# A change to a kernel

A Trainium2 kernel in raw Bass. Each change is traced through the code before it is run; then its result is given, and at the end why.

## The inputs

From the reference program:

~~~python
kernel_name = 'mk_perceiver_d1_seqx_r4_047d55'
~~~

The reference program's inputs, by name, type and shape:

~~~text
x: float32 [2, 64, 512]
ctx_2048: float32 [2, 1024, 512]
mask_BxSxS2_ff0: float32 [2, 64, 1024]
L0_xattn_wq: float32 [512, 512]
L0_xattn_bq: float32 [512]
L0_xattn_wk: float32 [512, 512]
L0_xattn_bk: float32 [512]
L0_xattn_wv: float32 [512, 512]
L0_xattn_bv: float32 [512]
L0_xattn_wo: float32 [512, 512]
L0_xattn_bo: float32 [512]
L0_attn_Wkd: float32 [128, 512]
L0_attn_bkd: float32 [128]
L0_attn_Wqd: float32 [384, 512]
L0_attn_bqd: float32 [384]
L0_attn_Wku: float32 [2048, 128]
L0_attn_bku: float32 [2048]
L0_attn_Wvu: float32 [2048, 128]
L0_attn_bvu: float32 [2048]
L0_attn_Wqu: float32 [2048, 384]
L0_attn_bqu: float32 [2048]
L0_attn_Wkr: float32 [1024, 512]
L0_attn_bkr: float32 [1024]
L0_attn_Wqr: float32 [1024, 384]
L0_attn_bqr: float32 [1024]
L0_attn_Wo: float32 [512, 2048]
L0_attn_bo: float32 [512]
L0_ffn_gate_w: float32 [16, 512]
L0_ffn_gate_b: float32 [16]
L0_ffn_w1_shared: float32 [512, 352]
L0_ffn_w2_shared: float32 [352, 512]
L0_ffn_w3_shared: float32 [512, 352]
L0_ffn_w1_routed: float32 [16, 512, 352]
L0_ffn_w2_routed: float32 [16, 352, 512]
L0_ffn_w3_routed: float32 [16, 512, 352]
~~~

## The kernel

This version passes the check below. Parts that the changes do not touch are left out, as marked.

~~~python
from contextlib import ExitStack
import concourse.bass as bass
from concourse import mybir
F32 = mybir.dt.float32
F32R = mybir.dt.float32r
BF16 = mybir.dt.bfloat16
ALU = mybir.AluOpType
ACT = mybir.ActivationFunctionType
AX = mybir.AxisListType
P = 128
B, S, D = 2, 64, 512
KEYS = 1024
KT = D // P
XH, XD = 16, 32
NPAIR = XH // 2
H, DH, DR = 16, 128, 64
DQ = 384
QT = DQ // P
HG = 4
NE, TOPK, FH = 16, 4, 352
FT = 3
FP = FT * P
CH = 512
ITEM = 2048
RAW = 3
ERAW = 4
# ... lines 27 to 31 left out
W13 = 2 * KT * FH
W2 = FT * D
def build(nc, a, out):
    ctx = ExitStack()
    with ctx:
        def sb(name, shape, dt=F32):
            return ctx.enter_context(nc.sbuf_tensor(name, shape, dt))
        def sem(name):
            return ctx.enter_context(nc.semaphore(name))
        raw = sb("raw", [P, RAW, ITEM])
        area = sb("area", [P, 17408])
        hl = sb("hl", [P, 2 * (W13 + W2) * 2], F32R)
# ... lines 44 to 51 left out
        EW = W13 + W2
        raws = raw[:, :, :].rearrange("p r n -> p (r n)")
        slots = [area[:, EW * i:EW * (i + 1)] for i in range(3)] + [raws[:, 0:EW]]
        eraw13 = [t[:, 0:W13] for t in slots]
        eraw2 = [t[:, W13:EW] for t in slots]
        qT = area[:, 9216:11264].rearrange("p (h t) -> p h t", h=H)
        kT = area[:, 11264:13312].rearrange("p (h t) -> p h t", h=H)
        vm = area[:, 13312:15360].rearrange("p (h d) -> p h d", h=H)
        krn = area[:, 15360:16384]
        qrn = area[:, 16384:17408]
        def pair(base):
            return [hl[:, base:base + ITEM], hl[:, base + ITEM:base + 2 * ITEM]]
# ... lines 64 to 71 stand in the diff
        ob = sb("ob", [P, D])
        yT = [sb("yTh", [P, KT, P], F32R), sb("yTl", [P, KT, P], F32R)]
        cT = [sb("cTh", [P, KT, P], F32R), sb("cTl", [P, KT, P], F32R)]
# ... lines 75 to 78 left out
        qrT = [qd[:, 1024:2048].rearrange("p (j t) -> p j t", j=8), qrn.rearrange("p (j t) -> p j t", j=8)]
# ... lines 80 to 83 left out
        bias_a = sb("bias_a", [P, D])
        bias_b = sb("bias_b", [P, D])
        swrow = sb("swrow", [P, D])
        rope = sb("rope", [P, 2, DR])
        ident = sb("ident", [P, P])
# ... lines 89 to 99 left out
        small = sb("small", [P, 64])
# ... lines 101 to 113 left out
        vv = [mask[:, 0:FH], mask[:, 512:512 + FH]]
        h3 = [qd[:, 0:FP], qd[:, 512:512 + FP]]
        hT = [t[:, 0:FT, :] for t in cT]
        proj = [ctx.enter_context(nc.psum_tensor(f"proj{i}", [P, 512], F32)) for i in range(2)]
        sps = ctx.enter_context(nc.psum_tensor("sps", [P, 1024], F32))
        tps = [ctx.enter_context(nc.psum_tensor(f"tps{i}", [P, 512], F32)) for i in range(2)]
        pvp = ctx.enter_context(nc.psum_tensor("pvp", [P, 512], F32))
        misc = ctx.enter_context(nc.psum_tensor("misc", [P, 512], F32))
# ... lines 122 to 133 stand in the diff
        consts = sem("consts")
        dve = sem("dve_step")
        ropek_step, up_nat, up_t = sem("rope_k_step"), sem("up_staged"), sem("up_t_mm")
# ... lines 137 to 143 stand in the diff
        q_mm, q_ready, qT_mm, qd_ready = sem("q_mm"), sem("q_ready"), sem("qT_mm"), sem("qd_ready")
        proj_mm, k_out, v_out = sem("proj_mm"), sem("k_out"), sem("v_out")
        s_mm, s_red, nm_ready, e_done = sem("scores_mm"), sem("scores_reduced"), sem("neg_max"), sem("exp_done")
        t_mm, pt_a, pt_d, pv_mm, o_done = sem("t_mm"), sem("pt_act"), sem("pt_dve"), sem("pv_mm"), sem("o_done")
        y_ready, yT_mm, yTh_r, yTl_r = sem("y_ready"), sem("yT_mm"), sem("yTh_ready"), sem("yTl_ready")
        down_mm, down_r, cT_mm, cTh_r, cTl_r = sem("down_mm"), sem("down_ready"), sem("cT_mm"), sem("cTh_ready"), sem("cTl_ready")
        kr_mm, krn_r, kr_roped, krT_mm, krT_r = sem("kr_mm"), sem("krn_ready"), sem("kr_roped"), sem("krT_mm"), sem("krT_ready")
        qr_mm, qr_roped, qrT_mm, qrT_r = sem("qr_mm"), sem("qr_roped"), sem("qrT_mm"), sem("qrT_ready")
        up_mm, up_out, vu_mm, vu_out = sem("up_mm"), sem("up_out"), sem("vu_mm"), sem("vu_out")
        ms_mm, mmax, mneg, me_done, mp_r = sem("mla_scores_mm"), sem("mla_max"), sem("mla_neg_max"), sem("mla_exp"), sem("mla_probs")
        qr_zero2 = sem("qr_zero_odd")
        mt_mm, mt_r, ma_mm, ma_hi, ma_lo = sem("mla_pT_mm"), sem("mla_pT"), sem("mla_attn_mm"), sem("mla_attn_hi"), sem("mla_attn_lo")
        wo_mm = sem("wo_mm")
        yT32, gate_mm, gate_e, padded = sem("yT_f32"), sem("gate_mm"), sem("gate_exp"), sem("h3_padded")
        pad_ready, tri_ready, qr_zero = sem("pad_ready"), sem("tri_ready"), sem("qr_zero")
        e13_in = [sem(f"e13_in{g}") for g in range(ERAW)]
        e2_in = [sem(f"e2_in{g}") for g in range(ERAW)]
        f_hi13, f_lo13, f_hi2, f_lo2 = sem("f_hi13"), sem("f_lo13"), sem("f_hi2"), sem("f_lo2")
        f_h1, f_h2, f_h1c, f_v, f_silu, f_h3 = sem("f_h1_mm"), sem("f_h2_mm"), sem("f_h1_copied"), sem("f_product"), sem("f_silu"), sem("f_h3")
        f_t, f_thi, f_tlo, f_out = sem("f_t_mm"), sem("f_t_hi"), sem("f_t_lo"), sem("f_out_mm")
        res_ready, out_done = sem("result_ready"), sem("out_done")
        stream = [(a["wk"], ITEM), (a["ctx"][0], ITEM), (a["wv"], ITEM)] + [(a["ctx"][c], ITEM) for c in (1, 2, 3)]
        N_X = len(stream)
        stream += [(a["wd"], ITEM)] + [(a["wkr"][j], ITEM) for j in range(2)] + [(a["wku"], ITEM)]
        stream = stream[:-1] + [(a["wqr"][j], QT * 512) for j in range(2)] + [(a["wku"], ITEM), (a["wvu"], ITEM)]
# ... lines 169 to 173 left out
        WD_Q, WKR_Q, WQR_Q, WKU_Q, WVU_Q, WQU_Q, WOM_Q = 6, 7, 9, 11, 12, 13, 17
# ... lines 175 to 191 left out
        def rows(v):
            return v.partition_broadcast(P)
# ... lines 194 to 196 left out
        def _(sp):
            def item(q):
                if q >= RAW:
                    sp.wait_ge(lo_done, q - RAW + 1)
                sp.dma_start(raw[:, q % RAW, 0:stream[q][1]], stream[q][0]).then_inc(raw_in[q % RAW], 16)
# ... lines 202 to 218 left out
            sp.dma_start(bkT[:, :], a["bkT"]).then_inc(bk_in, 16)
            sp.dma_start(wq_raw, a["wq"]).then_inc(wq_in, 16)
            item(3)
            sp.dma_start(bias_a[:, :], rows(a["bq"])).then_inc(bq_in, 16)
# ... lines 223 to 227 left out
            sp.dma_start(bias_b[:, :], rows(a["bv"])).then_inc(bv_in, 16)
            sp.dma_start(hbias[:, :, :], a["hbias"]).then_inc(small_in, 16)
            sp.dma_start(gw[:, :, :], a["gw"]).then_inc(small_in, 16)
            sp.dma_start(gb[:, :], rows(a["gb"])).then_inc(small_in, 16)
            sp.dma_start(rope[:, :, :], a["rope"]).then_inc(small_in, 16)
            for q in range(6, 13):
# ... lines 234 to 244 stand in the diff
            sp.wait_ge(pad_ready, 4)
            expert(3, a["w1r"][2], a["w3r"][2], a["w2r"][2])
            with sp.Fori(0, (NE - ERAW) // 4) as i:
# ... lines 248 to 253 left out
        def rotate(nceng, eng, t, b, step, base, done):
            tv = t.rearrange("p (h r) -> p h r", h=H)
            bv = b.rearrange("p (h r) -> p h r", h=H)
            half = DR // 2
            nceng.tensor_tensor(bv[:, :, 0:half], tv[:, :, half:DR],
                                rope[:, 1:2, 0:half].to_broadcast([P, H, half]), ALU.mult).then_inc(step, 1)
# ... lines 260 to 266 left out
        def _(gp):
# ... lines 268 to 288 left out
            gp.wait_ge(consts, 10)
            gp.wait_ge(q_ready, 1)
            gp.dma_start(bias_a[:, :], rows(a["bo"])).then_inc(bo_in, 16)
# ... lines 292 to 297 stand in the diff
            gp.wait_ge(pad_ready, 2)
            gp.wait_ge(xq_ready, 2)
            gp.dma_start(bias_b[:, :], rows(a["bd"])).then_inc(bd_in, 16)
            gp.wait_ge(q_mm, 2)
# ... lines 302 to 309 stand in the diff
            rotate(nc.gpsimd, gp, krn, qd[:, 0:1024], ropek_step, 0, kr_roped)
            gp.wait_ge(qrn_r, 2)
            rotate(nc.gpsimd, gp, qrn, qd[:, 1024:2048], ropeq_step, 0, qr_roped)
# ... lines 313 to 318 stand in the diff
            gp.wait_ge(pad_ready, 3)
            nc.gpsimd.memset(tri, 1.0).then_inc(tri_ready, 1)
            gp.wait_ge(tri_ready, 1)
            gp.affine_select(out=tri, in_=tri, compare_op=ALU.is_gt, fill=0.0, base=0,
                             pattern=[[1, NE], [-1, NE]], channel_multiplier=0).then_inc(tri_ready, 1)
            gp.wait_ge(lo_done, len(stream))
            gp.wait_ge(tri_ready, 2)
            nc.gpsimd.memset(eraw2[3][96:P, 2 * D:3 * D], 0.0).then_inc(pad_ready, 1)
            gp.wait_ge(pad_ready, 4)
            inverse_deviation(2)
            def lo2(n, g, s):
                gp.wait_ge(f_hi2, n + 1)
                nc.gpsimd.tensor_tensor(e2[g][1], eraw2[s], e2[g][0], ALU.subtract).then_inc(f_lo2, 1)
# ... lines 332 to 339 left out
        def _(act):
            def copy(o, i):
                return nc.scalar.activation(o, i, ACT.Copy)
# ... lines 343 to 346 left out
            def hi(q):
                w = stream[q][1]
                act.wait_ge(raw_in[q % RAW], 16 * (q // RAW + 1))
                slot_free(q)
                copy(where[q][0][:, 0:w], raw[:, q % RAW, 0:w]).then_inc(hi_done, 1)
            def k_evac(n):
                _, c, g = parts[n]
                act.wait_ge(proj_mm, n + 1)
                nc.scalar.activation(kbuf[:, g, (c % 2) * CH:(c % 2 + 1) * CH], proj[n % 2][:, :], ACT.Identity,
                                     bias=bkT[:, g:g + 1]).then_inc(k_out, 1)
            ks = [n for n, p in enumerate(parts) if p[0] == "K"]
            for h in range(2):
                for q in range(2):
                    c = slice(h * ITEM // 2, (h + 1) * ITEM // 2)
# ... lines 361 to 370 stand in the diff
                    copy(dst[:, 2 * k2:2 * k2 + 2, :].rearrange("p k n -> p (k n)"), tps[k2][:, :].bitcast(BF16)).then_inc(wT_ready, 1)
            hi(4)
            for n in ks[4:8]:
                k_evac(n)
# ... lines 375 to 377 left out
            def exp_pair(w):
                act.wait_ge(nm_ready, w + 1)
                s = sbuf[:, w % 3, :]
                nc.scalar.activation(s, s, ACT.Exp, bias=nmax[:, 16 + w:17 + w], accum_out=rsum[:, w:w + 1]).then_inc(e_done, 1)
            def pt_evac(w):
                act.wait_ge(t_mm, 2 * w + 1)
                if w >= 2:
                    act.wait_ge(pv_mm, w - 1)
                copy(ptbuf[:, w % 2, 0:512], tps[0][:, :]).then_inc(pt_a, 1)
            kq = list(ks[8:])
            for u in range(NPAIR):
                exp_pair(u)
                if u >= 2:
                    pt_evac(u - 2)
# ... lines 392 to 404 stand in the diff
            def yT_hi(n):
# ... lines 406 to 447 stand in the diff
                    t = pg[g][:, P * i:P * (i + 1)]
                    nc.scalar.activation(t, t, ACT.Exp, bias=mst[:, 16 + HG * g + i:17 + HG * g + i], scale=M_SCALE,
                                         accum_out=mst[:, 32 + HG * g + i:33 + HG * g + i]).then_inc(me_done, 1)
            def latent_pT(g):
# ... lines 452 to 454 left out
                copy(ptg[g % 2], ptp[g % 2]).then_inc(mt_r, 1)
            def attn_hi(g):
                act.wait_ge(ma_mm, g + 1)
                for i in range(HG):
                    h = HG * g + i
                    nc.scalar.activation(attnT[0][:, h, :], proj[g % 2][:, P * i:P * (i + 1)], ACT.Identity,
# ... lines 461 to 466 stand in the diff
            latent_pT(1)
            latent_exp(3)
            attn_hi(1)
# ... lines 470 to 477 stand in the diff
                    if not isinstance(n, int) or n >= 2:
                        act.wait_ge(f_h2, n - 1)
                c = slice(half * KT * FH, (half + 1) * KT * FH)
                copy(e13[g][0][:, c], eraw13[s][:, c]).then_inc(f_hi13, 1)
            def hi2(n, g, s, turn):
                act.wait_ge(e2_in[s], 32 * (turn + 1))
                if not isinstance(n, int) or n >= 2:
                    act.wait_ge(f_out, n - 1)
                copy(e2[g][0], eraw2[s]).then_inc(f_hi2, 1)
            def silu(m, g):
                act.wait_ge(f_v, m)
                nc.scalar.activation(vv[g], vv[g], ACT.Silu).then_inc(f_silu, 1)
            def t_hi(m):
                act.wait_ge(f_t, m + 1)
                copy(hT[0].rearrange("p k t -> p (k t)"), tps[0][:, 0:FP]).then_inc(f_thi, 1)
            def h1_copy(n, g, func=ACT.Copy):
                act.wait_ge(f_h1, n + 1)
# ... lines 495 to 502 stand in the diff
                t_hi(n - 1)
                if not last:
# ... lines 505 to 522 stand in the diff
                    step(4 * i + 3 + j, (3 + j) % 2, (3 + j) % ERAW, i if j == 0 else i + 1, i + 1)
            step(NE - 1, 1, 3, 3, 4)
            step(NE, 0, 0, 4, 0, last=True)
            silu(NE, 0)
            t_hi(NE)
        @block.vector
        def _(v):
            count = [0]
            def link(ins):
                count[0] += 1
                ins.then_inc(dve, 1)
                v.wait_ge(dve, count[0])
            def lo(q):
                w = stream[q][1]
                dst = where[q]
                v.wait_ge(hi_done, q + 1)
                nc.vector.tensor_tensor(dst[1][:, 0:w], raw[:, q % RAW, 0:w], dst[0][:, 0:w], ALU.subtract).then_inc(lo_done, 1)
            def v_evac(n):
                _, c, t = parts[n]
                v.wait_ge(proj_mm, n + 1)
                nc.vector.tensor_copy(vbuf[c // 2][:, (c % 2) * 4 + t, :], proj[n % 2][:, :]).then_inc(v_out, 1)
# ... lines 544 to 560 left out
            def quantise_weights(src, dst, n, loaded, done):
# ... lines 562 to 567 left out
                nc.vector.tensor_scalar(dst, src, ROUND, None, ALU.subtract).then_inc(done, 1)
            def scale_row(n):
                for t in range(4):
                    nc.vector.tensor_scalar(dg[:, t, :], ident[:, :], small[:, 16 * n + 4 + t:16 * n + 5 + t], None,
                                            ALU.mult).then_inc(diag, 1)
            def xqT_copy(n):
                v.wait_ge(xqT_mm, n + 1)
                nc.vector.tensor_copy(xqT[:, :], misc[:, 0:256].bitcast(BF16)).then_inc(xqT_ready, 1)
# ... lines 576 to 588 stand in the diff
                    v.wait_ge((hi_first, hi_done)[h], q + 1)
                    nc.vector.tensor_tensor(where[q][1][:, c], raw[:, q, c], where[q][0][:, c],
                                            ALU.subtract).then_inc((lo_first, lo_done)[h], 1)
# ... lines 592 to 600 left out
            lo(4)
            xqT_copy(0)
            v.wait_ge(consts, 6)
            scale_row(0)
            quantise_weights(wo_raw, wo_int, 1, wo_in, wo_q)
# ... lines 606 to 612 stand in the diff
            v.wait_ge(consts, 7)
            mv4 = misc[:, :].rearrange("p (g b q) -> p g b q", g=4, b=B)
            for r in range(4):
                rr = slice(XD * r, XD * (r + 1))
                for b in range(B):
                    dst = qdv[rr, b, :, :].rearrange("p (g two) q -> p g two q", two=2)[:, :, r // 2, (r % 2) * S:(r % 2 + 1) * S]
                    nc.vector.tensor_scalar(dst, mv4[rr, :, b, :], X_SCALE, None, ALU.mult).then_inc(qd_ready, 1)
            def reduce_pair(w):
                v.wait_ge(s_mm, w + 1)
                v.wait_ge((mask_in, mask1_in)[w // NPAIR], 32)
                if w >= 3:
                    v.wait_ge(t_mm, 2 * (w - 2))
                nc.vector.tensor_tensor_reduce(sbuf[:, w % 3, :], sps[:, :], mask[:, :], 1.0, -3e38, ALU.add, ALU.max,
                                               accum_out=nmax[:, w:w + 1]).then_inc(s_red, 1)
                v.wait_ge(s_red, w + 1)
                nc.vector.tensor_scalar(nmax[:, 16 + w:17 + w], nmax[:, w:w + 1], -1.0, None, ALU.mult).then_inc(nm_ready, 1)
            def pt_evac(w):
                v.wait_ge(t_mm, 2 * w + 2)
                if w >= 2:
                    v.wait_ge(pv_mm, w - 1)
                nc.vector.tensor_copy(ptbuf[:, w % 2, 512:1024], tps[1][:, :]).then_inc(pt_d, 1)
            def attend_out(b):
                v.wait_ge(e_done, (b + 1) * NPAIR)
                link(nc.vector.reciprocal(rsum[:, 16 + b * NPAIR:16 + (b + 1) * NPAIR], rsum[:, b * NPAIR:(b + 1) * NPAIR]))
                v.wait_ge(pv_mm, (b + 1) * NPAIR)
                pv4 = pvp[:, :].rearrange("p (j two d) -> p j two d", j=NPAIR, two=2)
                o4 = ob[:, :].rearrange("p (j two d) -> p j two d", j=NPAIR, two=2)
                for t in range(2):
                    rr = slice(S * t, S * (t + 1))
                    nc.vector.tensor_tensor(o4[S * b:S * (b + 1), :, t, :], pv4[rr, :, t, :],
                                            rsum[rr, 16 + b * NPAIR:16 + (b + 1) * NPAIR].unsqueeze(2).to_broadcast([S, NPAIR, XD]),
# ... lines 644 to 663 stand in the diff
            take_row(1)
            attend_out(1)
            v.wait_ge(o_done, 4)
            v.wait_ge(bv_in, 16)
# ... lines 668 to 674 stand in the diff
            def yT_lo(n):
                v.wait_ge(yTh_r, n)
                nc.vector.tensor_tensor(yT[1][:, :, :].rearrange("p k t -> p (k t)"), misc[:, :],
                                        yT[0][:, :, :].rearrange("p k t -> p (k t)"), ALU.subtract).then_inc(yTl_r, 1)
            yT_lo(1)
# ... lines 680 to 685 stand in the diff
            v.wait_ge(brope_in, 32)
            for j in range(2):
# ... lines 688 to 699 stand in the diff
                nc.vector.tensor_tensor(dst[:, 4 * j:4 * j + 4, :], tps[n % 2][:, :].rearrange("p (h t) -> p h t", h=4),
                                        hbias[:, which, 4 * j:4 * j + 4].unsqueeze(2).to_broadcast([P, 4, P]),
                                        ALU.add).then_inc(up_out, 1)
# ... lines 703 to 722 stand in the diff
                for i in range(HG):
                    c = slice(P * i, P * (i + 1))
                    nc.vector.tensor_tensor_reduce(pg[g][:, c], sgp[g][:, c], cmask[:, :], 1.0, -3e38, ALU.add, ALU.max,
                                                   accum_out=mst[:, HG * g + i:HG * g + i + 1]).then_inc(mmax, 1)
                v.wait_ge(mmax, HG * (g + 1))
                nc.vector.tensor_scalar(mst[:, 16 + HG * g:16 + HG * (g + 1)], mst[:, HG * g:HG * (g + 1)], -M_SCALE, None,
                                        ALU.mult).then_inc(mneg, 1)
            def latent_norm(g):
# ... lines 731 to 734 left out
                nc.vector.tensor_tensor(pgv, pgv, r.unsqueeze(2).to_broadcast([P, HG, P]), ALU.mult).then_inc(mp_r, 1)
            def attn_lo(g):
                v.wait_ge(ma_hi, HG * (g + 1))
                for i in range(HG):
# ... lines 739 to 774 stand in the diff
                link(nc.vector.reciprocal(lg[:, 2, :], lg[:, 1, :]))
                link(nc.vector.tensor_tensor(lg[:, 3, :], lg[:, 2, :], gb[:, :], ALU.add))
                other = lg[:, 3, :].unsqueeze(1).to_broadcast([P, NE, NE])
                own = lg[:, 3, :].unsqueeze(2).to_broadcast([P, NE, NE])
                link(nc.vector.tensor_tensor(rk[:, 0, :, :], other, own, ALU.is_gt))
                link(nc.vector.tensor_tensor(rk[:, 1, :, :], other, own, ALU.is_equal))
                v.wait_ge(tri_ready, 2)
                link(nc.vector.tensor_tensor(rk[:, 1, :, :], rk[:, 1, :, :], tri, ALU.mult))
                link(nc.vector.tensor_tensor(rk[:, 0, :, :], rk[:, 0, :, :], rk[:, 1, :, :], ALU.add))
                link(nc.vector.tensor_reduce(lg[:, 4, :], rk[:, 0, :, :], AX.X, ALU.add))
                link(nc.vector.tensor_scalar(lg[:, 5, :], lg[:, 4, :], float(TOPK), None, ALU.is_lt))
                link(nc.vector.tensor_tensor(lg[:, 4, :], lg[:, 5, :], lg[:, 3, :], ALU.mult))
                link(nc.vector.tensor_reduce(small[:, 52:53], lg[:, 4, :], AX.X, ALU.add))
                link(nc.vector.reciprocal(small[:, 53:54], small[:, 52:53]))
                link(nc.vector.tensor_scalar(probs[:, :], lg[:, 4, :], small[:, 53:54], None, ALU.mult))
            for g in range(2):
                nc.vector.memset(h3[g][:, FH:FP], 0.0).then_inc(padded, 1)
            def product(m, g, out_t, done):
                v.wait_ge(f_h1c, m + 1)
                v.wait_ge(f_h2, m + 1)
                nc.vector.tensor_tensor(out_t, h1c[g], h2p[g], ALU.mult).then_inc(done, 1)
            def weigh(m, g):
                v.wait_ge(f_silu, m)
                if not isinstance(m, int) or m >= 2:
                    v.wait_ge(f_t, m - 1)
                col = probs[:, m - 1:m] if isinstance(m, int) else probs[:, bass.ds(m - 1, 1)]
                nc.vector.tensor_scalar(h3[g][:, 0:FH], vv[g], col, None, ALU.mult).then_inc(f_h3, 1)
            def t_lo(m):
# ... lines 803 to 828 stand in the diff
            v.wait_ge(f_out, NE + 1)
            nc.vector.tensor_tensor(x[:, :], pvp[:, :], x[:, :], ALU.add).then_inc(res_ready, 1)
        @block.tensor
        def _(pe):
# ... lines 833 to 849 left out
            def part(n):
                kind, c, j = parts[n]
                slot = where[CTX_Q[c]]
                evacuated(n)
                if n == 0:
                    pe.wait_ge(lo_first, 2)
                else:
                    wait_item(CTX_Q[c])
                if kind == "V":
                    wait_item(2)
                for k in range(KT):
                    if n == 0 and k == KT // 2:
                        wait_item(1)
                    if kind == "K":
                        w = split(wk_hl, lambda t: ktile(t, k, P * j, P * (j + 1), D))
                        m = split(slot, lambda t: ktile(t, k, 0, CH, CH))
                    else:
                        w = split(slot, lambda t: ktile(t, k, P * j, P * (j + 1), CH))
                        m = split(wv_hl, lambda t: ktile(t, k, 0, D, D))
                    last = mm3(proj[n % 2][:, :], w, m, k == 0, k == KT - 1)
                last.then_inc(proj_mm, 1)
# ... lines 871 to 909 left out
            for n in range(14, 16):
                part(n)
            pe.wait_ge(q_ready, 1)
            for k in range(4):
# ... lines 914 to 921 stand in the diff
                    pe.wait_ge(s_red, w)
                for c in range(2):
                    last = nc.tensor.matmul(sps[:, CH * c:CH * (c + 1)], qdv[:, b, u, :], kbuf[:, u // 2, CH * c:CH * (c + 1)],
                                            start=True, stop=True)
                last.then_inc(s_mm, 1)
            def p_transposes(w):
                pe.wait_ge(e_done, w + 1)
                for c in range(2):
                    if w:
                        pe.wait_ge((pt_a, pt_d)[c], w)
                    for t in range(4):
                        last = nc.tensor.transpose(tps[c][:, P * t:P * (t + 1)],
                                                   sbuf[:, w % 3, CH * c + P * t:CH * c + P * (t + 1)], ident[:, :])
                    last.then_inc(t_mm, 1)
            def values(w):
                b, u = w // NPAIR, w % NPAIR
                if w == NPAIR:
                    pe.wait_ge(o_done, 2)
                pe.wait_ge(pt_a, w + 1)
                pe.wait_ge(pt_d, w + 1)
                for t in range(8):
# ... lines 943 to 951 stand in the diff
                nxt += 1
                if u >= 2:
                    p_transposes(u - 2)
                if u:
                    part(nxt)
# ... lines 957 to 975 stand in the diff
            values(2 * NPAIR - 1)
            pe.wait_ge(sw_row, 2)
# ... lines 978 to 1013 left out
            def up_transposes(n):
                pe.wait_ge(up_nat, n + 1)
                if n >= 2:
                    pe.wait_ge(up_out, n - 1)
                for t in range(4):
                    last = nc.tensor.transpose(tps[n % 2][:, P * t:P * (t + 1)], stage[n % 2][:, P * t:P * (t + 1)], ident[:, :])
                last.then_inc(up_t, 1)
            wait_item(WKU_Q)
            for j in range(4):
                if j >= 2:
                    pe.wait_ge(up_nat, j - 1)
# ... lines 1025 to 1030 left out
            for j in range(4):
                if j >= 2:
                    pe.wait_ge(vu_out, j - 1)
                last = mm3(proj[j % 2][:, :], split(cT, lambda t: t[:, 0, :]),
                           split(where[WVU_Q], lambda t: t[:, 512 * j:512 * (j + 1)]), True, True)
# ... lines 1036 to 1042 stand in the diff
                for k in range(QT):
# ... lines 1044 to 1066 stand in the diff
            def latent_scores(g):
                for i in range(HG):
                    h = HG * g + i
# ... lines 1070 to 1088 left out
            def latent_out(g):
# ... lines 1090 to 1092 left out
                for i in range(HG):
                    h = HG * g + i
                    last = mm3(wop[:, :], split(attnT, lambda t: t[:, h, :]), split(where[q], lambda t: ktile(t, i, 0, D, D)),
# ... lines 1096 to 1102 stand in the diff
            latent_values(1)
            latent_transposes(2)
            pe.wait_ge(mmax, HG * 3)
# ... lines 1106 to 1114 left out
            pe.wait_ge(yT32, 1)
# ... lines 1116 to 1145 left out
            def step(n, g, start=False):
                up(n, g, 0)
                h_transposes(n - 1, 1 - g)
                up(n, g, 1)
                down(n - 1, 1 - g, start=start)
# ... lines 1151 to 1214 left out
~~~

## The check

Each version is built for the chip and then run in the instruction-level simulator with its race detector on. The run must end, and the outputs must be finite and agree with the reference within bounds. A version can fail by a data race, a semaphore race, a deadlock, NaN or inf, wrong values, a read of memory that it has not written, or a refusal by the build. The simulator fills memory that was never written with NaN and refuses most reads of bytes that still belong to an earlier tile. The race detector takes semaphore waits and drains, with what follows from them, as order. Queue order serves between TensorE's matmuls and transposes, except in the row-tile case below; on another engine it does not order a compute instruction's write after an earlier compute instruction's read, whatever the distance. It also counts as data races, when nothing orders them, two engines on one PSUM bank and 32-partition quadrant, reads included; two matmuls from different row tiles of one tiling mode into one bank and quadrant; and two Pool instructions in which different Q7 cores both read or both write the same 16 partitions, the cores being counted from each operand's start partition. A wait on an engine's compute instruction covers its earlier compute instructions. Most reads of SBUF or PSUM bytes last written under another tensor's name are refused, padding included.

## Change 1, to the kernel above

~~~diff
--- before.py
+++ after.py
@@ -64,8 +64,10 @@
         wk_hl, wv_hl = pair(0), pair(2 * ITEM)
         ring_hl = [pair((4 + 2 * r) * ITEM) for r in range(2)]
         attnT = [t.rearrange("p (h t) -> p h t", h=H) for t in wk_hl]
-        e13 = [[hl[:, (2 * g + s) * (W13 + W2):(2 * g + s) * (W13 + W2) + W13] for s in range(2)] for g in range(2)]
-        e2 = [[hl[:, (2 * g + s) * (W13 + W2) + W13:(2 * g + s + 1) * (W13 + W2)] for s in range(2)] for g in range(2)]
+        def halves_of(g, lo_, hi_):
+            return [hl[:, (2 * (1 - g) + i) * EW + lo_:(2 * (1 - g) + i) * EW + hi_] for i in range(2)]
+        e13 = [halves_of(g, 0, W13) for g in range(2)]
+        e2 = [halves_of(g, W13, EW) for g in range(2)]
         x = sb("x", [P, D])
         y = sb("y", [P, D])
         tmp = sb("tmp", [P, D])
@@ -122,12 +124,11 @@
         up_ps = [misc[:, :], pvp[:, :]]
         sgp = [sps[:, 0:512], sps[:, 512:1024], tps[0][:, :], tps[1][:, :]]
         ptp = [misc[:, :], pvp[:, :]]
-        qrtp = [misc, pvp]
         wop = tps[0]
         h2p = [sps[:, 0:FH], sps[:, 512:512 + FH]]
         raw_in = [sem(f"raw_in{i}") for i in range(RAW)]
         hi_done, lo_done = sem("hi_done"), sem("lo_done")
-        x_second, bk_in, qrn_r, ropeq_step, f_lo13h = sem("x_second"), sem("bk_in"), sem("qrn_ready"), sem("rope_q_step"), sem("f_lo13_half")
+        x_second, x_bias, bk_in, qrn_r, ropeq_step, f_lo13h = sem("x_second"), sem("x_bias"), sem("bk_in"), sem("qrn_ready"), sem("rope_q_step"), sem("f_lo13_half")
         x_in, wq_in, wo_in, small_in, mask_in = sem("x_in"), sem("wq_in"), sem("wo_in"), sem("small_in"), sem("mask_in")
         bq_in, bv_in, brope_in = sem("bq_in"), sem("bv_in"), sem("brope_in")
         bo_in, bd_in, bom_in, mask1_in = sem("bo_in"), sem("bd_in"), sem("bom_in"), sem("mask1_in")
@@ -137,7 +138,7 @@
         first_in = [sem(f"first_in{i}") for i in range(2)]
         hi_first, lo_first = sem("hi_first"), sem("lo_first")
         stats, vareps, rstd = sem("ln_stats"), sem("ln_var_eps"), sem("ln_rstd")
-        swq_ready, wq_q, wo_q = sem("sw_ready"), sem("wq_quantised"), sem("wo_quantised")
+        wq_q, wo_q = sem("wq_quantised"), sem("wo_quantised")
         xq_ready, xqT_mm, xqT_ready = sem("xq_ready"), sem("xqT_mm"), sem("xqT_ready")
         wT_mm, wT_ready = sem("wT_mm"), sem("wT_ready")
         sw_mm, sw_row, diag = sem("sw_mm"), sem("sw_row"), sem("diag_ready")
@@ -234,11 +235,10 @@
                 item(q)
             sp.wait_ge(pad_ready, 2)
             expert(0, a["w1s"], a["w3s"], a["w2s"])
-            item(13)
-            item(14)
-            item(15)
+            for q in range(WQU_Q, WQU_Q + 4):
+                item(q)
             expert(1, a["w1r"][0], a["w3r"][0], a["w2r"][0])
-            for q in range(16, len(stream)):
+            for q in range(WOM_Q, WOM_Q + 4):
                 item(q)
             sp.wait_ge(pad_ready, 3)
             expert(2, a["w1r"][1], a["w3r"][1], a["w2r"][1])
@@ -292,6 +292,8 @@
             gp.wait_ge(s_red, NPAIR)
             gp.dma_start(mask[0:S, :], a["mask"][S:P, :]).then_inc(mask1_in, 16)
             gp.dma_start(mask[S:P, :], a["mask"][S:P, :]).then_inc(mask1_in, 16)
+            gp.wait_ge(x_bias, 1)
+            gp.dma_start(bias_a[:, :], rows(a["bom"])).then_inc(bom_in, 16)
             gp.wait_ge(pv_mm, 2 * NPAIR)
             for i in range(2):
                 nc.gpsimd.memset(eraw2[i][96:P, 2 * D:3 * D], 0.0).then_inc(pad_ready, 1)
@@ -302,8 +304,6 @@
             gp.dma_start(brope[:, 0:1024], rows(a["bkr"])).then_inc(brope_in, 16)
             gp.dma_start(brope[:, 1024:2048], rows(a["bqr"])).then_inc(brope_in, 16)
             inverse_deviation(1)
-            gp.wait_ge(x_second, 1)
-            gp.dma_start(bias_a[:, :], rows(a["bom"])).then_inc(bom_in, 16)
             gp.wait_ge(krn_r, 2)
             gp.wait_ge(small_in, 64)
             gp.wait_ge(s_mm, 2 * NPAIR)
@@ -313,6 +313,9 @@
             gp.wait_ge(qr_roped, 1)
             nc.gpsimd.memset(qd[DR:P, 1024:2048], 0.0).then_inc(qr_zero, 1)
             gp.wait_ge(qr_zero, 1)
+            gp.wait_ge(qrT_mm, 2)
+            nc.gpsimd.memset(qrn[0:DR, :], 0.0).then_inc(qr_zero2, 1)
+            gp.wait_ge(qr_zero2, 1)
             gp.wait_ge(ms_mm, 4)
             nc.gpsimd.memset(eraw2[2][96:P, 2 * D:3 * D], 0.0).then_inc(pad_ready, 1)
             gp.wait_ge(ma_mm, 4)
@@ -361,10 +364,12 @@
                     act.wait_ge((first_in, raw_in)[h][q], 16)
                     copy(where[q][0][:, c], raw[:, q, c]).then_inc((hi_first, hi_done)[h], 1)
             hi(2)
+            act.wait_ge(bk_in, 16)
+            k_evac(ks[0])
+            k_evac(ks[1])
             hi(3)
-            act.wait_ge(bk_in, 16)
-            for n in ks[0:4]:
-                k_evac(n)
+            k_evac(ks[2])
+            k_evac(ks[3])
             def wT_evac(dst, n):
                 for k2 in range(2):
                     act.wait_ge(wT_mm, 2 * n + k2 + 1)
@@ -392,13 +397,13 @@
                 if u:
                     k_evac(kq.pop(0))
             k_evac(kq.pop(0))
+            exp_pair(NPAIR)
             pt_evac(NPAIR - 2)
             pt_evac(NPAIR - 1)
-            for u in range(NPAIR):
+            for u in range(1, NPAIR):
                 w = NPAIR + u
                 exp_pair(w)
-                if u >= 1:
-                    pt_evac(w - 1)
+                pt_evac(w - 1)
                 if u in (1, 3, 5, 6):
                     hi(6 + (1, 3, 5, 6).index(u))
             pt_evac(2 * NPAIR - 1)
@@ -406,42 +411,45 @@
                 act.wait_ge(yT_mm, n)
                 copy(yT[0][:, :, :].rearrange("p k t -> p (k t)"), misc[:, :]).then_inc(yTh_r, 1)
             yT_hi(1)
+            hi(10)
             act.wait_ge(cT_mm, 1)
             copy(cT[0][:, :, :].rearrange("p k t -> p (k t)"), misc[:, :]).then_inc(cTh_r, 1)
-            hi(10)
             hi(11)
             hi(12)
+            hi(13)
             def up_stage(n):
                 act.wait_ge(up_mm, n + 1)
                 if n >= 2:
                     act.wait_ge(up_t, n - 1)
                 copy(stage[n % 2], up_ps[n % 2]).then_inc(up_nat, 1)
-            for j in range(4):
-                up_stage(j)
-            hi(13)
-            for j in range(4):
+            def value_evac(j):
                 act.wait_ge(vu_mm, j + 1)
                 copy(vm[:, 4 * j:4 * j + 4, :].rearrange("p h d -> p (h d)"), proj[j % 2][:, :]).then_inc(vu_out, 1)
-                if j == 1:
-                    hi(14)
+            for j in range(3):
+                up_stage(j)
+            hi(14)
+            up_stage(3)
+            value_evac(0)
+            value_evac(1)
             hi(15)
+            value_evac(2)
+            value_evac(3)
+            up_stage(4)
             hi(16)
-            up_stage(4)
-            hi(17)
-            up_stage(5)
-            hi(18)
-            up_stage(6)
-            hi(19)
-            up_stage(7)
             for j in range(2):
                 act.wait_ge(krT_mm, j + 1)
                 copy(krT[:, 4 * j:4 * j + 4, :].rearrange("p j t -> p (j t)"), proj[j][:, :]).then_inc(krT_r, 1)
+            up_stage(5)
+            hi(17)
+            up_stage(6)
             act.wait_ge(qrT_mm, 2)
             act.wait_ge(qr_zero, 1)
             for j in range(2):
                 for e in range(2):
                     rr = slice(DR * e, DR * (e + 1))
-                    copy(qrT[e][rr, 4 * j:4 * j + 4, :].rearrange("p j t -> p (j t)"), qrtp[j][rr, :]).then_inc(qrT_r, 1)
+                    copy(qrT[e][rr, 4 * j:4 * j + 4, :].rearrange("p j t -> p (j t)"), proj[j][rr, :]).then_inc(qrT_r, 1)
+            up_stage(7)
+            hi(18)
             def latent_exp(g):
                 act.wait_ge(mneg, g + 1)
                 for i in range(HG):
@@ -461,6 +469,7 @@
                                          bias=hbias[:, 2, h:h + 1]).then_inc(ma_hi, 1)
             latent_exp(0)
             latent_exp(1)
+            hi(19)
             latent_pT(0)
             latent_exp(2)
             attn_hi(0)
@@ -470,8 +479,8 @@
             latent_pT(2)
             attn_hi(2)
             latent_pT(3)
+            hi(20)
             attn_hi(3)
-            hi(20)
             def hi13(n, g, s, turn, half):
                 if half == 0:
                     act.wait_ge(e13_in[s], 32 * (turn + 1))
@@ -495,8 +504,8 @@
                 if not isinstance(n, int) or n >= 2:
                     act.wait_ge(f_h3, n - 1)
                 nc.scalar.activation(h1c[g], proj[g][:, 0:FH], func).then_inc(f_h1c, 1)
-            def step(n, g, s, turn, turn_next, first=False, last=False):
-                if not first:
+            def step(n, g, s, turn, turn_next, last=False):
+                if not isinstance(n, int) or n >= 2:
                     silu(n - 1, 1 - g)
                 if not last:
                     hi13(n + 1, 1 - g, (s + 1) % ERAW, turn_next, 0)
@@ -505,18 +514,19 @@
                     hi13(n + 1, 1 - g, (s + 1) % ERAW, turn_next, 1)
                 h1_copy(n, g)
                 hi2(n, g, s, turn)
-            act.wait_ge(wo_mm, 4)
-            act.wait_ge(pad_ready, 4)
+            act.wait_ge(wo_mm, 3)
             hi13(0, 0, 0, 0, 0)
             hi13(0, 0, 0, 0, 1)
+            hi2(0, 0, 0, 0)
+            act.wait_ge(wo_mm, 4)
+            hi13(1, 1, 1, 0, 0)
             yT_hi(2)
+            copy(tmp[:, :], misc[:, :]).then_inc(yT32, 1)
+            hi13(1, 1, 1, 0, 1)
             act.wait_ge(gate_mm, 1)
             nc.scalar.activation(lg[:, 0, :], misc[:, 0:NE], ACT.Exp, scale=-1.0).then_inc(gate_e, 1)
-            hi13(1, 1, 1, 0, 0)
             h1_copy(0, 0, ACT.Silu)
-            hi2(0, 0, 0, 0)
-            hi13(1, 1, 1, 0, 1)
-            step(1, 1, 1, 0, 0, first=True)
+            step(1, 1, 1, 0, 0)
             step(2, 0, 2, 0, 0)
             with act.Fori(0, (NE - 4) // 4) as i:
                 for j in range(4):
@@ -576,13 +586,10 @@
             def take_row(n):
                 v.wait_ge(sw_mm, n + 1)
                 nc.vector.tensor_copy(swrow[:, :], misc[:, :]).then_inc(sw_row, 1)
-            def dequantise(dst, n, bias, bias_in):
+            def dequantise(n):
                 v.wait_ge(sw_row, n + 1)
                 v.wait_ge(q_mm, n + 1)
-                link(nc.vector.scalar_tensor_tensor(dst, misc[:, :], small[:, 33 + n:34 + n], swrow[:, :], ALU.mult, ALU.mult))
-                v.wait_ge(bias_in, 16)
-                nc.vector.tensor_tensor(dst, dst, bias[:, :], ALU.add).then_inc(q_ready, 1)
-                v.wait_ge(q_ready, n + 1)
+                link(nc.vector.scalar_tensor_tensor(tmp[:, :], misc[:, :], small[:, 33 + n:34 + n], swrow[:, :], ALU.mult, ALU.mult))
             for h in range(2):
                 for q in range(2):
                     c = slice(h * ITEM // 2, (h + 1) * ITEM // 2)
@@ -606,7 +613,9 @@
             take_row(0)
             v_evac(vs[4])
             v_evac(vs[5])
-            dequantise(tmp[:, :], 0, bias_a, bq_in)
+            dequantise(0)
+            v.wait_ge(bq_in, 16)
+            nc.vector.tensor_tensor(tmp[:, :], tmp[:, :], bias_a[:, :], ALU.add).then_inc(q_ready, 1)
             v_evac(vs[6])
             v_evac(vs[7])
             v.wait_ge(qT_mm, 1)
@@ -644,20 +653,25 @@
                                             ALU.mult).then_inc(o_done, 1)
             lo(5)
             vq = list(vs[8:])
+            v_evac(vq.pop(0))
             for u in range(NPAIR):
                 reduce_pair(u)
-                v_evac(vq.pop(0))
+                if vq:
+                    v_evac(vq.pop(0))
                 if u >= 2:
                     pt_evac(u - 2)
+            reduce_pair(NPAIR)
             pt_evac(NPAIR - 2)
             pt_evac(NPAIR - 1)
-            reduce_pair(NPAIR)
+            reduce_pair(NPAIR + 1)
             attend_out(0)
-            for u in range(1, NPAIR):
+            pt_evac(NPAIR)
+            scale_row(1)
+            v.wait_ge(bo_in, 16)
+            nc.vector.tensor_tensor(x[:, :], x[:, :], bias_a[:, :], ALU.add).then_inc(x_bias, 1)
+            for u in range(2, NPAIR):
                 reduce_pair(NPAIR + u)
                 pt_evac(NPAIR + u - 1)
-                if u == 1:
-                    scale_row(1)
                 if u in (2, 4, 6, 7):
                     lo(6 + (2, 4, 6, 7).index(u))
             pt_evac(2 * NPAIR - 1)
@@ -668,7 +682,8 @@
             link(nc.vector.tensor_tensor(ob[:, :], ob[:, :], bias_b[:, :], ALU.add))
             quantise_rows(ob[:, :], 1)
             xqT_copy(1)
-            dequantise(tmp[:, :], 1, bias_a, bo_in)
+            dequantise(1)
+            v.wait_ge(x_bias, 1)
             nc.vector.tensor_tensor(x[:, :], x[:, :], tmp[:, :], ALU.add).then_inc(x_second, 1)
             v.wait_ge(x_second, 1)
             layer_norm(1)
@@ -680,6 +695,7 @@
             v.wait_ge(down_mm, 1)
             v.wait_ge(bd_in, 16)
             nc.vector.tensor_tensor(tmp[:, :], proj[0][:, :], bias_b[:, :], ALU.add).then_inc(down_r, 1)
+            lo(10)
             v.wait_ge(cTh_r, 1)
             nc.vector.tensor_tensor(cT[1][:, :, :].rearrange("p k t -> p (k t)"), misc[:, :],
                                     cT[0][:, :, :].rearrange("p k t -> p (k t)"), ALU.subtract).then_inc(cTl_r, 1)
@@ -688,12 +704,13 @@
                 v.wait_ge(kr_mm, j + 1)
                 nc.vector.tensor_tensor(krn[:, 512 * j:512 * (j + 1)], sps[:, 512 * j:512 * (j + 1)],
                                         brope[:, 512 * j:512 * (j + 1)], ALU.add).then_inc(krn_r, 1)
-            lo(10)
+            lo(11)
             for j in range(2):
                 v.wait_ge(qr_mm, j + 1)
                 nc.vector.tensor_tensor(qrn[:, 512 * j:512 * (j + 1)], sps[:, 512 * j:512 * (j + 1)],
                                         brope[:, 1024 + 512 * j:1024 + 512 * (j + 1)], ALU.add).then_inc(qrn_r, 1)
-                lo(11 + j)
+                if j == 0:
+                    lo(12)
             def up_evac(n, dst, which):
                 v.wait_ge(up_t, n + 1)
                 j = n % 4
@@ -703,20 +720,19 @@
             v.wait_ge(small_in, 64)
             up_evac(0, kT, 0)
             up_evac(1, kT, 0)
+            lo(13)
             up_evac(2, kT, 0)
-            lo(13)
+            lo(14)
             up_evac(3, kT, 0)
-            for q in (14, 15, 16):
-                lo(q)
+            lo(15)
             up_evac(4, qT, 1)
+            lo(16)
+            up_evac(5, qT, 1)
             lo(17)
-            up_evac(5, qT, 1)
-            lo(18)
             up_evac(6, qT, 1)
-            lo(19)
             up_evac(7, qT, 1)
-            v.wait_ge(qrT_mm, 2)
-            nc.vector.memset(qrn[0:DR, :], 0.0).then_inc(qr_zero2, 1)
+            v.wait_ge(bom_in, 16)
+            nc.vector.tensor_tensor(x[:, :], x[:, :], bias_a[:, :], ALU.add).then_inc(x_bias, 1)
             v.wait_ge(consts, 10)
             def latent_mask(g):
                 v.wait_ge(ms_mm, g + 1)
@@ -739,36 +755,37 @@
                     h = HG * g + i
                     nc.vector.scalar_tensor_tensor(attnT[1][:, h, :], proj[g % 2][:, P * i:P * (i + 1)], hbias[:, 2, h:h + 1],
                                                    attnT[0][:, h, :], ALU.add, ALU.subtract).then_inc(ma_lo, 1)
+            def lo13(n, g, s, half):
+                v.wait_ge(f_hi13, 2 * n + 1 + half)
+                c = slice(half * KT * FH, (half + 1) * KT * FH)
+                nc.vector.tensor_tensor(e13[g][1][:, c], eraw13[s][:, c], e13[g][0][:, c], ALU.subtract)\
+                    .then_inc(f_lo13h if half == 0 else f_lo13, 1)
             latent_mask(0)
             latent_mask(1)
+            lo(18)
             latent_norm(0)
             latent_mask(2)
             latent_norm(1)
             latent_mask(3)
+            lo(19)
             latent_norm(2)
             attn_lo(0)
             latent_norm(3)
             attn_lo(1)
             attn_lo(2)
+            lo(20)
             attn_lo(3)
-            lo(20)
-            v.wait_ge(bom_in, 16)
+            lo13(0, 0, 0, 0)
             v.wait_ge(wo_mm, 4)
-            link(nc.vector.tensor_tensor(tmp[:, :], wop[:, :], bias_a[:, :], ALU.add))
-            link(nc.vector.tensor_tensor(x[:, :], x[:, :], tmp[:, :], ALU.add))
+            v.wait_ge(x_bias, 2)
+            link(nc.vector.tensor_tensor(x[:, :], wop[:, :], x[:, :], ALU.add))
             link(nc.vector.bn_stats(st[:, 0:6], x[:, :]))
             nc.vector.bn_aggr(mv[:, :], st[:, 0:6]).then_inc(stats, 1)
-            def lo13(n, g, s, half):
-                v.wait_ge(f_hi13, 2 * n + 1 + half)
-                c = slice(half * KT * FH, (half + 1) * KT * FH)
-                nc.vector.tensor_tensor(e13[g][1][:, c], eraw13[s][:, c], e13[g][0][:, c], ALU.subtract)\
-                    .then_inc(f_lo13h if half == 0 else f_lo13, 1)
-            lo13(0, 0, 0, 0)
+            lo13(0, 0, 0, 1)
             normalise(2)
-            lo13(0, 0, 0, 1)
+            lo13(1, 1, 1, 0)
             yT_lo(2)
-            nc.vector.tensor_copy(tmp[:, :], misc[:, :]).then_inc(yT32, 1)
-            lo13(1, 1, 1, 0)
+            lo13(1, 1, 1, 1)
             def routing():
                 v.wait_ge(gate_e, 1)
                 link(nc.vector.tensor_scalar(lg[:, 1, :], lg[:, 0, :], 1.0, None, ALU.add))
@@ -803,26 +820,22 @@
                 v.wait_ge(f_thi, m + 1)
                 nc.vector.tensor_tensor(hT[1].rearrange("p k t -> p (k t)"), tps[0][:, 0:FP],
                                         hT[0].rearrange("p k t -> p (k t)"), ALU.subtract).then_inc(f_tlo, 1)
-            def step(n, g, s, first=False, last=False):
-                if not first:
-                    product(n - 1, 1 - g, vv[1 - g], f_v)
-                    weigh(n - 1, 1 - g)
-                if not last:
-                    lo13(n + 1, 1 - g, (s + 1) % ERAW, 0)
+            def step(n, g, s):
+                lo13(n + 1, 1 - g, (s + 1) % ERAW, 0)
                 t_lo(n - 1)
-                if not last:
-                    lo13(n + 1, 1 - g, (s + 1) % ERAW, 1)
+                product(n, g, vv[g], f_v)
+                lo13(n + 1, 1 - g, (s + 1) % ERAW, 1)
+                weigh(n, g)
+            routing()
             v.wait_ge(padded, 2)
             product(0, 0, h3[0][:, 0:FH], f_h3)
-            lo13(1, 1, 1, 1)
-            routing()
-            step(1, 1, 1, first=True)
+            step(1, 1, 1)
             step(2, 0, 2)
             with v.Fori(0, (NE - 4) // 4) as i:
                 for j in range(4):
                     step(4 * i + 3 + j, (3 + j) % 2, (3 + j) % ERAW)
             step(NE - 1, 1, 3)
-            step(NE, 0, 0, last=True)
+            t_lo(NE - 1)
             product(NE, 0, vv[0], f_v)
             weigh(NE, 0)
             t_lo(NE)
@@ -914,8 +927,6 @@
                 last = nc.tensor.transpose(misc[:, P * k:P * (k + 1)], tmp[:, P * k:P * (k + 1)], ident[:, :])
             last.then_inc(qT_mm, 1)
             w_transposes(wo_int, 1, wo_q)
-            pe.wait_ge(k_out, 8)
-            pe.wait_ge(qd_ready, 8)
             def scores(w):
                 b, u = w // NPAIR, w % NPAIR
                 if w:
@@ -943,9 +954,12 @@
                     last = nc.tensor.matmul(pvp[:, 64 * u:64 * (u + 1)], ptbuf[:, w % 2, P * t:P * (t + 1)],
                                             vbuf[b][:, t, 64 * u:64 * (u + 1)], start=(t == 0), stop=(t == 7))
                 last.then_inc(pv_mm, 1)
+            part(16)
+            pe.wait_ge(k_out, 8)
+            pe.wait_ge(qd_ready, 8)
             pe.wait_ge(v_out, 8)
             pe.wait_ge(wT_ready, 4)
-            nxt = 16
+            nxt = 17
             for u in range(NPAIR):
                 scores(u)
                 part(nxt)
@@ -957,19 +971,20 @@
                     nxt += 1
                 if u >= 2:
                     values(u - 2)
-            part(nxt)
+            pe.wait_ge(k_out, 10)
+            scores(NPAIR)
             p_transposes(NPAIR - 2)
+            p_transposes(NPAIR - 1)
             values(NPAIR - 2)
-            p_transposes(NPAIR - 1)
             pe.wait_ge(k_out, 16)
             pe.wait_ge(v_out, 16)
-            for u in range(NPAIR):
-                w = NPAIR + u
+            scores(NPAIR + 1)
+            values(NPAIR - 1)
+            p_transposes(NPAIR)
+            for w in range(NPAIR + 2, 2 * NPAIR):
                 scores(w)
-                if u:
-                    p_transposes(w - 1)
-                if u != 1:
-                    values(w - 2 if u else w - 1)
+                p_transposes(w - 1)
+                values(w - 2)
             p_transposes(2 * NPAIR - 1)
             row_of_scales(1)
             values(2 * NPAIR - 2)
@@ -1036,7 +1051,7 @@
                 last.then_inc(vu_mm, 1)
                 if j == 0:
                     up_transposes(3)
-            for j in range(4):
+            def query_up(j):
                 q = WQU_Q + j
                 wait_item(q)
                 pe.wait_ge(up_nat, j + 3)
@@ -1044,23 +1059,24 @@
                     last = mm3(up_ps[j % 2], split(cT, lambda t: t[:, 1 + k, :]),
                                split(where[q], lambda t: ktile(t, k, 0, 512, 512)), k == 0, k == QT - 1)
                 last.then_inc(up_mm, 1)
-                if j:
-                    up_transposes(4 + j - 1)
+            def rope_transposes(t4, done):
+                for i in range(2):
+                    for t in range(4):
+                        last = nc.tensor.transpose(proj[i][:, P * t:P * (t + 1)], t4[:, 512 * i + P * t:512 * i + P * (t + 1)], ident[:, :])
+                    last.then_inc(done, 1)
+            query_up(0)
             pe.wait_ge(kr_roped, 1)
             pe.wait_ge(vu_out, 4)
-            for i in range(2):
-                for t in range(4):
-                    last = nc.tensor.transpose(proj[i][:, P * t:P * (t + 1)], krn[:, 512 * i + P * t:512 * i + P * (t + 1)], ident[:, :])
-                last.then_inc(krT_mm, 1)
-            up_transposes(7)
+            rope_transposes(krn, krT_mm)
+            query_up(1)
+            up_transposes(4)
+            query_up(2)
+            up_transposes(5)
             pe.wait_ge(qr_roped, 1)
-            pe.wait_ge(up_nat, 8)
-            for i in range(2):
-                for t in range(4):
-                    last = nc.tensor.transpose(qrtp[i][:, P * t:P * (t + 1)], qrn[:, 512 * i + P * t:512 * i + P * (t + 1)], ident[:, :])
-                last.then_inc(qrT_mm, 1)
-            pe.wait_ge(up_out, 8)
             pe.wait_ge(krT_r, 2)
+            rope_transposes(qrn, qrT_mm)
+            query_up(3)
+            up_transposes(6)
             pe.wait_ge(qrT_r, 4)
             pe.wait_ge(qr_zero2, 1)
             pe.wait_ge(qrn_r, 2)
@@ -1096,7 +1112,10 @@
                                h == 0, h == H - 1)
                 last.then_inc(wo_mm, 1)
             for g in range(4):
+                pe.wait_ge(up_out, 5 + g)
                 latent_scores(g)
+                if g == 0:
+                    up_transposes(7)
             latent_transposes(0)
             latent_transposes(1)
             latent_values(0)
~~~

### Trace

1. Hunks in order.
- `e13`/`e2`: group g moves to the other half of `hl`.
- `qrtp` and `swq_ready` dropped; `x_bias` added.
- SP: item 16 moves before `expert(1)`.
- Pool: the `bom` DMA into `bias_a` now follows `x_bias>=1`; `memset(qrn[0:DR])` moves from DVE to Pool.
- ACT: `k_evac`, `exp_pair(8)`, `hi(10..20)` reordered; `qrT` copies read `proj[j]`; `wo_mm>=3` precedes `hi13(0)`/`hi2(0)`; `pad_ready>=4` removed; `tmp<-misc` copy moves to ACT.
- DVE: `dequantise` split; two bias adds into `x`; `lo(q)`, `reduce_pair`, `v_evac` reordered; expert `step` rewritten.
- PE: `part(16)` hoisted; `scores(8)`, `scores(9)` earlier; `query_up`, `rope_transposes` into `proj`; `up_out>=5+g` before `latent_scores(g)`.

2. Part count. `nxt` starts at 17; u=0 runs one part, u=1..7 two each: 15 parts, 17..31. With `part(16)` that is 16..31, so dropping the trailing `part(nxt)` matches. DVE: one `v_evac` first, seven more at u=0..6, eight in all. Can the first block? `part(16)` precedes PE's waits on `k_out>=8`, `qd_ready>=8`, and DVE has issued the `qd_ready` writes before it. No cycle; `evacuated` is left out.

3. Early `scores(8)`. It reads `kbuf[:, 0, :]` for b=1 after `k_out>=10`. `parts` is left out; the constant fits g=0 of both chunks only if K parts run g-major there, which the printed lines cannot show. `sps` reuse: `pe.wait_ge(s_red, w)` gives `s_red>=8`. `reduce_pair(8)` waits `mask1_in>=32` (Pool, after `s_red>=8`) and `t_mm>=12` (`p_transposes(5)` at u=7). Met. ACT `exp_pair(8)` needs only `nm_ready>=9`, raised by that reduce.

4. Tail order on PE: `p_transposes(6)` needs `pt_a,pt_d>=6` (evac 5, at u=7 on both). `p_transposes(7)` needs evac 6, which needs `t_mm>=13/14` and `pv_mm>=5`; `values(5)` ran at u=7, giving 6. `values(6)` needs 7, met. `pt_evac(7)` needs `pv_mm>=6`. `scores(9)` needs `s_red>=9`; `reduce_pair(9)` needs `s_mm>=10`, `t_mm>=14`. `values(7)` needs evac 7, before `reduce_pair(9)` on DVE. `attend_out(0)` needs `pv_mm>=8`. `p_transposes(8)` needs `e_done>=9`. Loop w=10: `scores(10)` needs `s_red>=10`; `p_transposes(9)` needs `pt_d>=9`, from `pt_evac(8)` after `attend_out(0)`; `values(8)` needs `o_done>=2`. All are raised without depending on later PE work.

5. First `x` bias add. It reads `bias_a` after `bo_in>=16`; that DMA follows `q_ready>=1`, still attached to the bq add. It writes `x`: earlier DVE reads (first layer norm) are covered by the many `link` waits since. The `bom` DMA waits `x_bias>=1`, so it follows the read. Pool blocks there before `pv_mm>=16`, and the add needs nothing later from Pool. The `x_second` add waits `x_bias>=1` and follows the `link` on `tmp`. The sum x+bo+dequantised is unchanged. `dequantise(1)` writes `tmp` after `q_mm>=2`, which PE raises after the q transposes read `tmp`.

6. `q_ready` add: DVE no longer waits on it, but the next DVE user of `tmp` comes after `qT_mm>=1`, which follows PE's `q_ready>=1`.

7. Second `x` bias add: does it race the `layer_norm(1)` reads of `x`? DVE has since waited `yTh_r>=1`, which follows `yT_mm`, hence `y_ready`, raised by the last of these DVE reads itself; a wait covers that instruction and that engine's earlier instructions. `bom_in>=16` orders the `bias_a` read. `x_bias>=2` precedes the `wop` add; the two increments come from one engine, and the second follows DVE's own wait for 1.

8. `proj` reuse. `rope_transposes(krn)` waits `vu_out>=4`; `rope_transposes(qrn)` waits `krT_r>=2`; both readers are ACT. Later writes to `proj` follow `qrT_r>=4`. ACT reads of `proj[j]` overlap PE `query_up(3)` into `pvp`, another bank.

9. Stream cycle check, q=13..20. `hi(q)` needs `item(q)`, needing `lo_done>=q-2`. `slot_free` is left out; two ring slots imply `hi(q)` waits for the consumer of q-2. `hi(13)` after `hi(12)`: item 11's consumer yields `up_mm` 1..4; j=2 waits `up_nat>=1` from `up_stage(0)`, which ACT issues after `hi(13)`. If `hi(13)` waited for all of WKU's matmuls this would be a cycle. However `where` is left out: with `wk_hl`, `wv_hl` and the ring, the slot of item 13 is not shown, and `hi(14)` is placed after `up_stage(2)`, where `up_mm>=4` becomes reachable (`up_nat>=2`), and `hi(15)` after `value_evac(1)`, where `vu_mm>=4` becomes reachable. That placement fits a distance of three, not two, correcting the guess above. `hi(16)` then needs `query_up(0)`, and `up_stage(4)` precedes it; `hi(17)` follows `up_stage(5)`, `hi(18)` `up_stage(6)`, `hi(19)` `up_stage(7)`. Consistent.

10. DVE side: `lo(13)` precedes `up_evac(2)`, `lo(14)` precedes `up_evac(3)`; `up_t>=4` comes at vu j=0. `lo(16)` needs `hi(16)`, needing item 16, now issued before `expert(1)`. `up_transposes(4)` waits `up_out>=3`, `(5)` `>=4`, `(6)` `>=5`; `up_evac(4)` follows `lo(15)`. `lo(17)` needs `hi(17)` after `krT_mm>=2`, `up_stage(5)`; reachable. `query_up(3)` needs `lo(16)` and `up_nat>=6`.

11. Pool memset of `qrn[0:64]`. It waits `qrT_mm>=2`, covering PE reads of `qrn`. ACT writes `qrT[1][64:128]`, disjoint bytes in SBUF. Pool-to-Pool: the previous memset is closed by `qr_zero>=1`, this one by `qr_zero2>=1` before the next. `qrT_mm` needs `qr_roped`, raised earlier on Pool.

12. `latent_scores`. g=0 needs `qT` heads 0..3 (`up_out>=5`), g=3 `>=8`. g=2 writes `tps[0]`, last read by `up_evac(6)`, count 7: matches `5+2`. g=3 writes `tps[1]`, read by `up_evac(7)`: 8. `up_transposes(7)` needs `up_nat>=8`, `up_out>=6`. `latent_transposes` into `misc`/`pvp` follow `up_nat>=8`.

13. Expert 0 early. W13=2816, W2=1536, EW=4352. `e13[0]`,`e2[0]` now span `hl[8704:17408]`: the ring (8192..16384) and its tail. Group 1 spans 0..8704: `attnT` (0..4096), `wv_hl`, the first 512 of ring 0. ACT writes group 0 after `wo_mm>=3`, while `latent_out(3)` may still read item 20. By the distance-three rotation, items 17..20 put item 20 on item 17's slot; safe only if that is `wv_hl` (4096..8192), the one free pair outside group 0. `where` is left out; the swap has that shape. DVE `lo13(0,..,0)` inherits the order through `f_hi13`. `hi13(1)` waits `wo_mm>=4`.

14. Removed `pad_ready>=4`: `hi2(0)` reads `eraw2[0]` padding written by Pool at `pad_ready` 1..2; `e2_in[0]>=32` follows SP's `pad_ready>=2`. Slots 2, 3 follow SP waits 3 and 4. Pool's `lo2(0)` follows `f_hi2>=1`.

15. `tmp<-misc` on ACT against DVE `yT_lo(2)` reading `misc`. `yT_lo(2)` waits `yTh_r>=2`, raised by `yT_hi(2)`'s copy. The very next ACT instruction, `copy(tmp, misc).then_inc(yT32, 1)`, reads all of bank `misc` again. DVE's subtract waits only on `yTh_r`; between them `lo13(1,1,1,0)` waits `f_hi13>=3`, an earlier ACT instruction. ACT waits on no `yTl_r` before the copy. Nothing orders the two reads. The Trainium skill, PSUM — Partial Sum Buffer, states that ScalarE and VectorE reads on one bank and quadrant collide; the check counts this as a data race. Previously both reads were on DVE.

16. Expert loop: `product(n)` needs `f_h1c>=n+1` from ACT `step(n)`; `weigh(n)` needs `silu(n)` at the start of ACT `step(n+1)`, needing `f_v>=n`. `lo13(n+1,1)` needs `hi13`, issued before `h1_copy(n)`. No cycle.

17. The unordered ACT and DVE reads of `misc` in step 15 rest wholly on printed lines and hold on every schedule. Steps 9 and 13 depend on left-out lines and show no fault. The forecast is a PSUM bank conflict, reported as a data race.

Verdict before the run: it fails with a data race (chance of passing: 10 in 100).

### Result

The version failed with a data race.

~~~text
PsumBankConflict: PSUM bank conflict (core 0): DVE READ(misc) and the earlier Activation READ(misc) both use PSUM bank 7, partitions 0-31, and nothing orders them: the earlier instruction is Activation instruction #137 and engine DVE is only synchronized with Activation instructions through #136.
Prior Instruction I-617 : ACT Activation out=[dt.float32@tmp_set:[[512, 128], [1, 512]]] in=[dt.float32@misc_set:[[512, 128], [1, 512]], 0, 1, 0] func=ActivationFunctionType.Copy  update:S[yT_f32]++1
Current Instruction I-1225 : DVE TensorTensor wait:S[yTh_ready]>=2 out=[dt.float32r@yTl_set:[[512, 128], [1, 512]]] in=[dt.float32@misc_set:[[512, 128], [1, 512]], dt.float32r@yTh_set:[[512, 128], [1, 512]]] op=AluOpType.subtract  update:S[yTl_ready]++1
~~~

## Trying a fix

Step 15 found this fault: Activation instruction #137 is the `tmp` copy, and I-1225 is `yT_lo(2)`, synchronized only through #136. The ACT copy must wait for `yTl_r>=2`, which also keeps the PE gate write behind both `misc` reads through `yT32`.

~~~diff
--- before.py
+++ after.py
@@ -522,4 +522,5 @@
             hi13(1, 1, 1, 0, 0)
             yT_hi(2)
+            act.wait_ge(yTl_r, 2)
             copy(tmp[:, :], misc[:, :]).then_inc(yT32, 1)
             hi13(1, 1, 1, 0, 1)
~~~

The second `yT_lo` raises `yTl_r` to 2, so the copy follows the DVE read. No cycle arises: before that subtract DVE needs `f_hi13>=3` and `yTh_r>=2`, both raised by earlier ACT instructions. `yT32` now covers both readers before the gate write. The remaining risk is a fault in the rewritten expert loop that this race hid; its printed counts agree, so a pass is likely. Chance of passing: 85 in 100.

The patched version passed the check.

The pass confirms that the ACT wait orders the two reads of `misc`, and that no fault hidden behind the race stops the check; the patched version was not run on a chip. It cures the fault and keeps the copy on ACT. It gives up the overlap of that copy with the DVE subtract, and ACT's `hi13(1, 1, 1, 0, 1)` now also stands behind that wait.

## Why change 1 failed

The rule comes from the check: two engines on one PSUM bank and quadrant need an order, reads included. Before the change the subtract and the fp32 copy were both DVE instructions behind `yTh_r`. On the chip the results could be wrong too when the reads overlap: the Trainium skill, "PSUM — Partial Sum Buffer", states that ScalarE and VectorE reads then raise `PSUM_COLLISION` and mostly return wrong data.

The trace in hindsight. Step 15 decided it, naming the pair that the message reports. Step 9's distance of three was a guess from placement, since `slot_free` and `where` are not printed, so that claim was unsupported rather than shown. Steps 2, 3 and 13 also rested on left-out lines (`evacuated`, `parts`, `where`). The patched version keeps all these lines and passes, so those doubts are closed for the simulator's check only. Step 5's unchanged sum holds for its terms only: the fp32 adds now run in another order, so the rounding may differ. The trace named no second fault, and the run showed none.

To carry over. When an access to a PSUM tile moves to another engine, list the other engines' accesses to the same bank and 32-partition quadrant, reads included. Check that semaphore waits or drains order each of them before or after the moved instruction itself; a wait that covers only the instruction before it is not enough. Two reads need ordering here as much as a read and a write.
